# A change to a kernel

A Trainium2 kernel in raw Bass. Each change is traced through the code before it is run; then its result is given, and at the end why.

## The inputs

From the reference program:

~~~python
kernel_name = 'mk_recurrent_d2_jaxref_r8_6437e5'
~~~

The reference program's inputs, by name, type and shape:

~~~text
L0_attn_hidden_states: float32 [4, 1024, 256]
L0_attn_Wq: float32 [256, 256]
L0_attn_bq: float32 [256]
L0_attn_Wk: float32 [128, 256]
L0_attn_bk: float32 [128]
L0_attn_Wv: float32 [128, 256]
L0_attn_bv: float32 [128]
L0_attn_Wo: float32 [256, 256]
L0_attn_bo: float32 [256]
L0_attn_rand_matrix: float32 [8, 16]
L0_ffn_wg: float32 [8, 256]
L0_ffn_w1: float32 [8, 256, 352]
L0_ffn_w2: float32 [8, 176, 256]
L1_attn_Wq: float32 [256, 256]
L1_attn_bq: float32 [256]
L1_attn_Wk: float32 [256, 256]
L1_attn_bk: float32 [256]
L1_attn_Wv: float32 [256, 256]
L1_attn_bv: float32 [256]
L1_attn_Wo: float32 [256, 256]
L1_attn_bo: float32 [256]
L1_ffn_gate_w: float32 [16, 256]
L1_ffn_expert_gate_up: float32 [16, 352, 256]
L1_ffn_expert_down: float32 [16, 256, 176]
L1_ffn_shared_gate_up: float32 [1408, 256]
L1_ffn_shared_down: float32 [256, 704]
L1_ffn_shared_gate_vec: float32 [1, 256]
~~~

## The kernel

This version passes the check below. Parts that the changes do not touch are left out, as marked.

~~~python
from contextlib import ExitStack, contextmanager
import concourse.bass as bass
from concourse import mybir
F32 = mybir.dt.float32
F32R = mybir.dt.float32r
BF16 = mybir.dt.bfloat16
ALU = mybir.AluOpType
ACT = mybir.ActivationFunctionType
AX = mybir.AxisListType
P = 128
BATCH, SEQ, HID = 4, 1024, 256
TOKENS = BATCH * SEQ
TILES = TOKENS // P
KT = HID // P
CHUNK = 512
CHUNKS = TOKENS // CHUNK
TPC = CHUNK // P
# ... lines 18 to 24 stand in the diff
NEG = -1e30
ROUND = 1.5 * 2.0 ** 23
TWO_PI = 6.283185005187988
MID = 176
E0, TOP0 = 8, 2
E1, TOP1 = 16, 4
RW1 = E1 + 2
SHARED = 704
MIDS = -(-SHARED // P)
HALF = MID // 2
WU = 2 * MID
WE = KT * WU + 2 * HID
WT = 2 * KT * P + HID
SLOTS0, SLOTS1 = TOKENS * TOP0 // P + E0 - 1, TOKENS * TOP1 // P + E1 - 1
GH = 4
GROUPS = HEADS // GH
STRIP = 32
QK_TILES = 2 * HID // P
STACK = 4 * D
ROWS = STACK + 2
ROUNDS = GROUPS * BATCH
PADDED = 96
SPAN = SEQ // CHUNK
@contextmanager
def phase(nc, shared=None):
    if shared is not None:
        yield shared
        return
    with ExitStack() as ctx:
        ctx.callback(nc.all_engine_barrier)
        with nc.Block() as block:
            yield ctx, block
def new_semaphore(nc, ctx, name):
    handle = ctx.enter_context(nc.semaphore(name))
    ctx.callback(lambda: nc.gpsimd.sem_clear(handle))
    return handle
class Steps:
    def __init__(self, eng, sem):
        self.eng, self.sem, self.n, self.base = eng, sem, 0, 0
    def link(self, ins):
        self.n += 1
        ins.then_inc(self.sem, 1)
        self.eng.wait_ge(self.sem, self.base + self.n)
def three_passes(pe, out, w_hi, w_lo, x_hi, x_lo, kt, first=True, last=True, check=False):
    n = 0
    for k in range(kt):
        for w, x in ((w_hi, x_hi), (w_hi, x_lo), (w_lo, x_hi)):
            ins = pe.matmul(out, w(k), x(k), start=first and n == 0, stop=last and n == 3 * kt - 1,
                            skip_group_check=check)
            n += 1
    return ins
def tile_statistics(nc, ctx, tag, x_sb, mean_rstd):
# ... lines 77 to 83 left out
def standardise(nc, tag, mean_rstd, statistics, load=None, shared=None):
    LOADS = TILES // 4
    with phase(nc, shared) as (ctx, block):
        def sem(name):
            return new_semaphore(nc, ctx, f"{tag}_{name}")
        count, aggr_step = statistics(ctx)
        x_in = [sem(f"x_in{c}") for c in range(LOADS)] if load else []
        stats_done, root_done, mr_done = sem("stats_done"), sem("root_done"), sem("mr_done")
# ... lines 92 to 97 left out
        def _(dve):
            if load:
                for t in range(TILES):
                    dve.wait_ge(x_in[t // 4], 16)
                    count(dve, t)
            dve.wait_ge(aggr_step, TILES)
            ins = dve.tensor_scalar(mean_rstd[:, :, 1], mean_rstd[:, :, 1], EPS, None, ALU.add)
            ins.then_inc(stats_done, 1)
            dve.wait_ge(root_done, 1)
            dve.reciprocal(mean_rstd[:, :, 1], mean_rstd[:, :, 1]).then_inc(mr_done, 1)
            dve.wait_ge(mr_done, 1)
        @block.scalar
        def _(act):
            act.wait_ge(stats_done, 1)
            act.activation(mean_rstd[:, :, 1], mean_rstd[:, :, 1], ACT.Sqrt).then_inc(root_done, 1)
def split_weights(nc, tag, pairs, loads, scale=(), shared=None):
    with phase(nc, shared) as (ctx, block):
        w_in = new_semaphore(nc, ctx, f"{tag}_w_in")
        hi_done = new_semaphore(nc, ctx, f"{tag}_hi_done")
        lo_done = new_semaphore(nc, ctx, f"{tag}_lo_done")
        scaled = new_semaphore(nc, ctx, f"{tag}_scaled")
        @block.sync
        def _(sp):
            for dst, src in loads:
                sp.dma_start(dst, src).then_inc(w_in, 16)
        @block.vector
        def _(dve):
            dve.wait_ge(w_in, 16 * len(loads))
            for dst, src, factor in scale:
                dve.tensor_scalar(dst, src, factor, None, ALU.mult).then_inc(scaled, 1)
            if scale:
                dve.wait_ge(scaled, len(scale))
            for raw, hi, lo in pairs:
                dve.tensor_copy(hi, raw).then_inc(hi_done, 1)
            for n, (raw, hi, lo) in enumerate(pairs):
                dve.wait_ge(hi_done, n + 1)
                dve.tensor_tensor(lo, raw, hi.bitcast(F32), ALU.subtract).then_inc(lo_done, 1)
            if pairs:
                dve.wait_ge(lo_done, len(pairs))
def in_steps(eng, *stages, tiles=TILES, first=None):
    most = max(lag for lag, _ in stages)
    first = first or POS_TILES
    assert most <= first and first % POS_TILES == 0
    def step(n):
        for lag, stage in stages:
            if lag <= n < tiles + lag:
                stage(n - lag, (n - lag) % POS_TILES, (n - lag) // POS_TILES)
    for n in range(first):
        step(n)
    whole = tiles // POS_TILES
    with eng.Fori(first // POS_TILES, whole) as b:
        for i in range(POS_TILES):
            for lag, stage in stages:
                back = -(-(lag - i) // POS_TILES) if lag > i else 0
                stage(b * POS_TILES + (i - lag), (i - lag) % POS_TILES, b - back if back else b)
    for n in range(whole * POS_TILES, tiles + most):
        step(n)
def late(t, n):
    return not (isinstance(t, int) and t < n)
def tile_of(ap, t):
    return ap[:, bass.ds(t, 1), :].rearrange("p a n -> p (a n)")
def first_attention(nc, x_sb, rows, mean_rstd, empty, logits, wr, wqkv, bias, cos, sin, rblk, ident, o_dram, shared=None):
    NQ, NQK = HEADS * D, QK_HEADS * D
    NE = E0
    with phase(nc, shared) as (ctx, block):
        def sem(name):
            return new_semaphore(nc, ctx, f"fa_{name}")
        def sb(name, shape, dt=F32):
# ... lines 166 to 191 stand in the diff
            def keep(t, i, b):
                sp.wait_ge(xn_done, t + 1)
                sp.dma_start(tile_of(rows, t), xn[:, i % 2, :]).then_inc(kept[i % 2], 16)
            def store(t, i, b):
                seq = sp.snap(b) if not isinstance(b, int) else b
# ... lines 197 to 203 stand in the diff
        @block.vector
        def _(dve):
            def normalise(t, i, b):
                if late(t, 2):
                    dve.wait_ge(xT_done, t - 1)
                    dve.wait_ge(kept[i % 2], (t - i % 2) * 8)
                dve.tensor_scalar(xn[:, i % 2, :], tile_of(x_sb, t), mean_rstd[:, bass.ds(t, 1), 0],
                                  mean_rstd[:, bass.ds(t, 1), 1], ALU.subtract, ALU.mult).then_inc(xn_done, 1)
            def low_half(t, i, b):
                dve.wait_ge(hi_done, t + 1)
                dve.tensor_tensor(st_lo[:, i % 2, :], psT[i % 2][:, 0:HID], st_hi[:, i % 2, :].bitcast(F32), ALU.subtract)\
# ... lines 215 to 277 stand in the diff
                act.wait_ge(xT_done, t + 1)
                if late(t, 2):
                    act.wait_ge(logits_done, t - 1)
# ... lines 281 to 330 stand in the diff
                for half in range(2):
                    sin_i = sin[:, i, half * RF:half * RF + RF].unsqueeze(1).broadcast_to([P, QK_HEADS, RF])
                    other = (1 - half) * RF
                    pool.tensor_tensor(b3[:, :, half * RF:half * RF + RF], q3[:, :, other:other + RF], sin_i, ALU.mult)\
# ... lines 335 to 347 stand in the diff
                pe.wait_ge(xn_done, t + 1)
                if late(t, 2):
                    pe.wait_ge(lo_done, t - 1)
                for k in range(KT):
                    ins = pe.transpose(psT[i % 2][:, k * P:(k + 1) * P], xn[:, i % 2, k * P:(k + 1) * P], ident[:])
# ... lines 353 to 367 stand in the diff
                if late(t, 1):
                    pe.wait_ge(rotT_out, t)
                for k in range(NQK // P):
                    ins = pe.transpose(psR[:, k * P:(k + 1) * P], rot[:, i % 2, k * P:(k + 1) * P], ident[:])
                ins.then_inc(rotT_done, 1)
# ... lines 373 to 385 stand in the diff
    assert BUFS == TPC == QK_TILES
    NV = HID + RW1
    with phase(nc, shared) as (ctx, block):
        def sem(name):
            return new_semaphore(nc, ctx, f"ps_{name}")
        def sb(name, shape, dt=F32):
            return ctx.enter_context(nc.sbuf_tensor(f"ps_{name}", shape, dt))
        def ps(name, shape, n):
            return [ctx.enter_context(nc.psum_tensor(f"ps_{name}{i}", shape, F32)) for i in range(n)]
        xn = sb("xn", [P, 2, HID])
        st_hi, st_lo = sb("st_hi", [P, BUFS, HID], F32R), sb("st_lo", [P, BUFS, HID], F32R)
        v_st = sb("v_st", [P, BUFS, HEADS, STRIP])
        qk_hi, qk_lo = sb("qk_hi", [P, BUFS, CHUNK], F32R), sb("qk_lo", [P, BUFS, CHUNK], F32R)
        psT, psV, psK = ps("psT", [P, HID], 2), ps("psV", [P, CHUNK], 2), ps("psK", [P, CHUNK], BUFS)
        xn_done, xT_done, hi_done, lo_done, kept, v_done, v_out, logits_out, pads_done, qk_done, qkhi_out, qklo_out = (
            sem(x) for x in ("xn_done", "xT_done", "hi_done", "lo_done", "kept", "v_done", "v_out", "logits_out", "pads_done",
                             "qk_done", "qkhi_out", "qklo_out"))
        rows_kept = [sem(f"rows_kept{i}") for i in range(2)]
        saved = sem("saved")
        v_stored = [sem(f"v_stored{i}") for i in range(BUFS)]
        qk_stored = [sem(f"qk_stored{i}") for i in range(BUFS)]
        @block.vector
        def _(dve):
            def normalise(t, i, b):
                if late(t, 2):
                    dve.wait_ge(xT_done, t - 1)
                    dve.wait_ge(rows_kept[i % 2], (t - i % 2) * 8)
                dve.tensor_scalar(xn[:, i % 2, :], tile_of(x_sb, t), mean_rstd[:, bass.ds(t, 1), 0],
                                  mean_rstd[:, bass.ds(t, 1), 1], ALU.subtract, ALU.mult).then_inc(xn_done, 1)
            def low_half(t, i, b):
                dve.wait_ge(hi_done, t + 1)
                if late(t, BUFS):
                    dve.wait_ge(kept, (t - BUFS) * 2 + 2)
                    dve.wait_ge(v_done, t - (BUFS - 1))
                dve.tensor_tensor(st_lo[:, i % BUFS, :], psT[i % 2][:], st_hi[:, i % BUFS, :].bitcast(F32), ALU.subtract)\
                   .then_inc(lo_done, 1)
            def values(t, i, b):
                dve.wait_ge(v_done, t + 1)
                if late(t, BUFS):
                    dve.wait_ge(v_stored[i % BUFS], (t - i % BUFS) * 4)
                dve.tensor_tensor(v_st[:, i % BUFS, :, 0:D], psV[i % 2][:, 0:HID].rearrange("p (h d) -> p h d", d=D),
                                  bias_v[:].rearrange("p (h d) -> p h d", d=D), ALU.add).then_inc(v_out, 1)
            def qk_low_half(k, i, b):
                m = i % BUFS
                dve.wait_ge(qkhi_out, k + 1)
                if late(k, BUFS):
                    dve.wait_ge(qk_stored[m], (k - m) * 8)
                dve.scalar_tensor_tensor(qk_lo[:, m, :], psK[m][:], bias_qk[:, m:m + 1], qk_hi[:, m, :].bitcast(F32),
                                         ALU.add, ALU.subtract).then_inc(qklo_out, 1)
            dve.wait_ge(pads_done, 2 * BUFS)
            in_steps(dve, (0, normalise), (1, low_half), (2, values), (QK_LAG + 1, qk_low_half))
        @block.scalar
        def _(act):
            def high_half(t, i, b):
                act.wait_ge(xT_done, t + 1)
# ... lines 441 to 443 left out
                act.activation(st_hi[:, i % BUFS, :], psT[i % 2][:], ACT.Copy).then_inc(hi_done, 1)
            def keep_logits(t, i, b):
                act.wait_ge(v_out, t + 1)
                act.activation(tile_of(logits, t), psV[i % 2][:, HID:NV], ACT.Copy).then_inc(logits_out, 1)
# ... lines 448 to 453 left out
            def save(t, i, b):
# ... lines 455 to 457 left out
                for half, XT in enumerate((XT_hi, XT_lo)):
                    act.dma_start(xt_dram[half].rearrange("(b s) p k n -> b s p k n", s=SPAN)[bass.ds(b, 1), i // TPC]
                                  .rearrange("a p k n -> p (a k) n"), XT[:, :, bass.ds(t * P, CHUNK)].bitcast(F32)).then_inc(saved, 16)
            in_steps(act, (0, high_half), (QK_LAG, qk_high_half), (2, keep_logits), (QK_LAG + 1, save))
            act.wait_ge(saved, 32 * CHUNKS)
        @block.gpsimd
        def _(pool):
            for b in range(BUFS):
                pool.memset(v_st[:, b, :, D:D + 1], 1.0).then_inc(pads_done, 1)
                pool.memset(v_st[:, b, :, D + 1:STRIP], 0.0).then_inc(pads_done, 1)
            def keep(t, i, b):
                for done, st, XT in ((hi_done, st_hi, XT_hi), (lo_done, st_lo, XT_lo)):
                    pool.wait_ge(done, t + 1)
                    pool.tensor_copy(XT[:, :, bass.ds(t * P, P)], st[:, i % BUFS, :].rearrange("p (k n) -> p k n", k=KT))\
                        .then_inc(kept, 1)
            in_steps(pool, (0, keep))
        @block.tensor
        def _(pe):
            def transpose(t, i, b):
                pe.wait_ge(xn_done, t + 1)
                if late(t, 2):
                    pe.wait_ge(lo_done, t - 1)
                for k in range(KT):
                    ins = pe.transpose(psT[i % 2][:, k * P:(k + 1) * P], xn[:, i % 2, k * P:(k + 1) * P], ident[:])
                ins.then_inc(xT_done, 1)
            def values_and_logits(t, i, b):
                pe.wait_ge(lo_done, t + 1)
                if late(t, 2):
                    pe.wait_ge(logits_out, t - 1)
                three_passes(pe, psV[i % 2][:, 0:NV], lambda k: st_hi[:, i % BUFS, k * P:(k + 1) * P],
                             lambda k: st_lo[:, i % BUFS, k * P:(k + 1) * P], lambda k: w_vr[0][:, k, :],
                             lambda k: w_vr[1][:, k, :], KT).then_inc(v_done, 1)
            def features(k, i, b):
                m = i % BUFS
                if m == 0:
                    pe.wait_ge(kept, k * 2 + 2 * TPC)
                if late(k, BUFS):
                    pe.wait_ge(qklo_out, k - (BUFS - 1))
                chunk = bass.ds(k * P - m * P, CHUNK)
                three_passes(pe, psK[m][:], lambda j: w_qk[0][:, j, m * P:(m + 1) * P],
                             lambda j: w_qk[1][:, j, m * P:(m + 1) * P], lambda j: XT_hi[:, j, chunk],
                             lambda j: XT_lo[:, j, chunk], KT).then_inc(qk_done, 1)
            in_steps(pe, (0, transpose), (1, values_and_logits), (QK_LAG, features))
        @block.sync
        def _(sp):
            def store_v(t, i, b):
                sp.wait_ge(v_out, t + 1)
# ... lines 505 to 508 left out
            def store_qk(k, i, b):
                m = i % BUFS
                side, rows = m // KT, bass.ds(m % KT * P, P)
                first = i // TPC * CHUNK
                sp.wait_ge(qklo_out, k + 1)
                for half, st in enumerate((qk_hi, qk_lo)):
                    dst = qk_dram[half, side].rearrange("(b g) r n -> b (g r) n", g=GROUPS)[bass.ds(b, 1), rows, first:first + CHUNK]
                    sp.dma_start(dst.rearrange("a r n -> r (a n)"), st[:, m, :].bitcast(F32)).then_inc(qk_stored[m], 16)
            def keep_rows(t, i, b):
                sp.wait_ge(xn_done, t + 1)
                sp.dma_start(tile_of(x_sb, t), xn[:, i % 2, :]).then_inc(rows_kept[i % 2], 16)
            in_steps(sp, (0, keep_rows), (2, store_v), (QK_LAG + 1, store_qk))
            for i in range(2):
                sp.wait_ge(rows_kept[i], 8 * TILES)
            for b in range(BUFS):
                sp.wait_ge(v_stored[b], 16 * TILES // BUFS)
                sp.wait_ge(qk_stored[b], 32 * TILES // BUFS)
def route(nc, tag, logits, E, TOP, guard, NT, before, every, tile_ids, pos, wts, te, sig=None, shared=None):
    T = TILES
    with phase(nc, shared) as (ctx, block):
        def sem(name):
            return new_semaphore(nc, ctx, f"{tag}_{name}")
        def sb(name, shape, dt=F32):
            return ctx.enter_context(nc.sbuf_tensor(f"{tag}_{name}", shape, dt))
# ... lines 533 to 536 left out
        need, whole, more, ends, base = (sb(x, [P, E]) for x in ("need", "whole", "more", "ends", "base"))
        pos_f = sb("pos_f", [P, T, TOP])
        owner, owner_f = sb("owner", [1, NT, E]), sb("owner_f", [1, NT])
        psR = ctx.enter_context(nc.psum_tensor(f"{tag}_psR", [P, CHUNK], F32))
        steps, shifted, exp_done, gate_done, cum_done, prefix_done, rank_done, slots_done = (
            sem(x) for x in ("steps", "shifted", "exp_done", "gate_done", "cum_done", "prefix_done", "rank_done", "slots_done"))
        def over(x):
            return x.unsqueeze(2).broadcast_to([P, T, E])
# ... lines 545 to 549 left out
        def _(dve):
            s = Steps(dve, steps)
            s.link(dve.tensor_reduce(top[:, :], logits[:, :, 0:E], AX.X, ALU.max))
            dve.tensor_tensor(prob[:, :, :], logits[:, :, 0:E], over(top[:, :]), ALU.subtract).then_inc(shifted, 1)
            dve.wait_ge(exp_done, 1)
            s.link(dve.tensor_reduce(total[:, :], prob[:, :, :], AX.X, ALU.add))
            s.link(dve.reciprocal(total[:, :], total[:, :]))
            s.link(dve.tensor_tensor(left[:, :, :], prob[:, :, :], over(total[:, :]), ALU.mult))
            dve.wait_ge(rank_done, E)
            r3 = rank[:, :].unsqueeze(1).broadcast_to([P, T, E])
            for k in range(TOP):
                sk = same[k][:, :, :]
                s.link(dve.tensor_reduce(wts[:, :, k], left[:, :, :], AX.X, ALU.max))
                s.link(dve.tensor_tensor(sk, left[:, :, :], over(wts[:, :, k]), ALU.is_equal))
                s.link(dve.tensor_tensor(sk, sk, r3, ALU.mult))
                s.link(dve.tensor_reduce(one[:, :], sk, AX.X, ALU.max))
                s.link(dve.tensor_tensor(sk, over(one[:, :]), r3, ALU.is_equal))
                if k:
                    s.link(dve.tensor_tensor(used[:, :, :], same[0][:, :, :] if k == 1 else used[:, :, :], sk, ALU.add))
                if k < TOP - 1:
                    s.link(dve.scalar_tensor_tensor(left[:, :, :], sk, -4.0, left[:, :, :], ALU.mult, ALU.add))
            s.link(dve.tensor_copy(cum[:, :, :], used[:, :, :]))
            d = 1
            while d < T:
                pairs = cum[:, :, :].rearrange("p (a b) e -> p a b e", b=2 * d)
                ins = dve.tensor_tensor(pairs[:, :, d:2 * d, :], pairs[:, :, d:2 * d, :],
                                        pairs[:, :, d - 1:d, :].broadcast_to([P, T // (2 * d), d, E]), ALU.add)
# ... lines 577 to 639 left out
def sparse_experts(nc, tag, E, NT, te, w_hi, w_lo, xs_dram, ys_dram, ident, shared=None):
    XR, YR = 4, 4
    with phase(nc, shared) as (ctx, block):
        def sem(name):
            return new_semaphore(nc, ctx, f"{tag}_{name}")
        def sb(name, shape, dt=F32):
            return ctx.enter_context(nc.sbuf_tensor(f"{tag}_{name}", shape, dt))
        def ps(name):
            return [ctx.enter_context(nc.psum_tensor(f"{tag}_{name}{i}", [P, CHUNK], F32)) for i in range(2)]
# ... lines 649 to 652 left out
        psT, psU, psH, psY = ps("psT"), ps("psU"), ps("psH"), ps("psY")
        (xT_done, xhi_done, xlo_done, up_done, silu_done, h_done, hT_done, hhi_done, hlo_done, down_done, y_out) = (
            sem(x) for x in ("xT_done", "xhi_done", "xlo_done", "up_done", "silu_done", "h_done", "hT_done", "hhi_done", "hlo_done",
                             "down_done", "y_out"))
        x_in, stored = [sem(f"x_in{i}") for i in range(XR)], [sem(f"stored{i}") for i in range(YR)]
        @block.sync
        def _(sp):
# ... lines 660 to 665 left out
            def store(t, i, b):
# ... lines 667 to 674 left out
        def _(pe):
            def transpose(t, i, b):
# ... lines 677 to 679 left out
                for k in range(KT):
                    ins = pe.transpose(psT[i % 2][:, k * P:(k + 1) * P], xs[:, i % XR, k * P:(k + 1) * P], ident[:])
                ins.then_inc(xT_done, 1)
            def up(t, i, b):
# ... lines 684 to 688 left out
                for k in range(KT):
                    for x, w in ((x_hi, w_hi), (x_hi, w_lo), (x_lo, w_hi)):
                        ins = pe.matmul(psU[i % 2][:, 0:WU], x[:, i % 2, k * P:(k + 1) * P],
# ... lines 692 to 695 left out
            def transpose_h(t, i, b):
# ... lines 697 to 699 left out
                for k in range(2):
                    ins = pe.transpose(psH[i % 2][0:HALF, k * P:(k + 1) * P], h[:, i % 2, k * HALF:(k + 1) * HALF], ident[:])
                ins.then_inc(hT_done, 1)
            def down(t, i, b):
# ... lines 704 to 708 left out
                for k in range(2):
                    first = KT * WU + k * HID
                    for x, w in ((h_hi, w_hi), (h_hi, w_lo), (h_lo, w_hi)):
                        ins = pe.matmul(psY[i % 2][:, 0:HID], x[:, i % 2, k * P:(k + 1) * P],
# ... lines 713 to 761 left out
def gate_first(nc, tag, y_dram, pos, wts, got, x_sb, s_sb, x1_dram, count, shared=None):
    with phase(nc, shared) as (ctx, block):
        def sem(name):
            return new_semaphore(nc, ctx, f"{tag}_{name}")
# ... lines 766 to 768 left out
        first_done, comb_done, gate_done, mul_done, sum_done, stored = (
# ... lines 770 to 810 left out
def shared_and_gate(nc, tag, w_dram, xt_dram, y_dram, pos, wts, got, sig, x_dram, s_dram, out_dram, shared=None):
    NM = MIDS
    with phase(nc, shared) as (ctx, block):
        def sem(name):
            return new_semaphore(nc, ctx, f"{tag}_{name}")
        def sb(name, shape, dt=F32):
            return ctx.enter_context(nc.sbuf_tensor(f"{tag}_{name}", shape, dt))
# ... lines 818 to 826 left out
        psG, psU = ([ctx.enter_context(nc.psum_tensor(f"{tag}_{n}{i}", [P, CHUNK], F32)) for i in range(2)] for n in ("psG", "psU"))
        psY = [ctx.enter_context(nc.psum_tensor(f"{tag}_psY{i}", [P, TPC, HID], F32)) for i in range(2)]
        w_in = [sem(f"w_in{i}") for i in range(RAW)]
        xt_in, g_in, stored = ([sem(f"{n}{i}") for i in range(2)] for n in ("xt_in", "g_in", "stored"))
# ... lines 831 to 836 left out
        def _(sp):
            def features(g):
                if g >= 2:
                    sp.wait_ge(up_done, (g - 1) * NM)
                for half, X in enumerate((X_hi, X_lo)):
                    sp.dma_start(X[:, g % 2, :, :].bitcast(F32), xt_dram[half, g]).then_inc(xt_in[g % 2], 16)
# ... lines 843 to 847 left out
            def store(g):
# ... lines 849 to 872 left out
        def _(act):
# ... lines 874 to 888 left out
            def first(t):
# ... lines 890 to 959 left out
        def _(pe):
            def up(g, j):
# ... lines 962 to 968 left out
                for half, out in ((0, psG[b]), (1, psU[b])):
                    col = lambda k: (half * KT + k) * P
                    ins = three_passes(pe, out[:, :], lambda k: w_hi[:, j, col(k):col(k) + P], lambda k: w_lo[:, j, col(k):col(k) + P],
                                       lambda k: X_hi[:, g % 2, k, :], lambda k: X_lo[:, g % 2, k, :], KT)
                ins.then_inc(up_done, 1)
            def down(g, j):
# ... lines 975 to 978 left out
                for m in range(TPC):
                    ins = three_passes(pe, psY[g % 2][:, m, :], lambda k: h_hi[:, b, m * P:(m + 1) * P],
                                       lambda k: h_lo[:, b, m * P:(m + 1) * P],
                                       lambda k: w_hi[:, j, 2 * KT * P:WT], lambda k: w_lo[:, j, 2 * KT * P:WT], 1,
                                       first=j == 0 and m % 2 == 0, last=j == NM - 1, check=True)
# ... lines 984 to 992 left out
def causal_attention(nc, qk_dram, v_dram, ident, mask_qk, ident_b, m_dram, ao_dram, pos, rows, xs_dram, sent, shared=None):
    SLOTS = 3
    with phase(nc, shared) as (ctx, block):
        def sem(name):
            return new_semaphore(nc, ctx, f"ca_{name}")
        def sb(name, shape, dt=F32):
            return ctx.enter_context(nc.sbuf_tensor(f"ca_{name}", shape, dt))
        QS, KS = sb("QS", [PADDED, SLOTS, GH, SEQ], F32R), sb("KS", [PADDED, SLOTS, GH, SEQ], F32R)
        zero_rows = sb("zero_rows", [2, CHUNK])
        VA = sb("VA", [P, SLOTS, POS_TILES, GH * STRIP])
# ... lines 1003 to 1020 left out
        OT = sb("OT", [P, CHUNK])
# ... lines 1022 to 1025 left out
        psS = [ctx.enter_context(nc.psum_tensor(f"ca_psS{i}", [P, CHUNK], F32)) for i in range(SLOTS)]
        psO = ctx.enter_context(nc.psum_tensor("ca_psO", [P, CHUNK], F32))
# ... lines 1028 to 1045 left out
        def first(n):
# ... lines 1047 to 1121 left out
        def _(dve):
            def unit(n, slot, u):
# ... lines 1124 to 1127 left out
                dst = part[:, k0 // CHUNK, h0:h0 + nh, qt]
                dve.tensor_reduce(dst, psM[(slot * NU + u) % SLOTS][:, 0:nh * w].rearrange("p (h k) -> p h k", h=nh), AX.X, ALU.max)\
                   .then_inc(unit_out, 1)
            def whole(n):
# ... lines 1132 to 1197 left out
        def _(pe):
            def unit(n, slot, u):
# ... lines 1200 to 1204 left out
                for h in range(nh):
                    ins = pe.matmul(bank[:, h * w:(h + 1) * w], QS[:, slot, h0 + h, qt * P:(qt + 1) * P],
                                    KS[:, slot, h0 + h, k0:k0 + w], start=True, stop=not diag, skip_group_check=True)
                if diag:
                    m = min(w, 2 * P)
                    mask = mask_qk[:, 2 * P - m:2 * P].unsqueeze(1).broadcast_to([P, nh, m])
                    ins = pe.matmul(bank[:, 0:nh * w].rearrange("p (h k) -> p h k", h=nh)[:, :, w - m:w], ident_b[:, :], mask,
# ... lines 1212 to 1225 left out
            def values(n, slot, s):
# ... lines 1227 to 1233 left out
                for h in range(GH):
                    ins = pe.matmul(psO[STRIP * h:STRIP * (h + 1), off:CHUNK], VA[:, slot, kt, STRIP * h:STRIP * (h + 1)],
# ... lines 1236 to 1238 left out
            def transpose_out(n, c):
# ... lines 1240 to 1247 left out
                for q in range(TPC):
                    ins = pe.transpose(psX[:, q * P:(q + 1) * P], OT[:, q * P:(q + 1) * P], ident[:, :])
# ... lines 1250 to 1296 left out
def project_out(nc, tag, o_tile, keep, s_dram, ident, wo_dram, bo_dram, scale, E, w_dram, w_hi, w_lo, shared=None):
    with phase(nc, shared) as (ctx, block):
        def sem(name):
            return new_semaphore(nc, ctx, f"{tag}_{name}")
        def sb(name, shape):
            return ctx.enter_context(nc.sbuf_tensor(f"{tag}_{name}", shape, F32))
# ... lines 1303 to 1310 left out
        psT = [ctx.enter_context(nc.psum_tensor(f"{tag}_psT{i}", [P, HID], F32)) for i in range(2)]
# ... lines 1312 to 1315 left out
        stored = [sem(f"stored{i}") for i in range(BUFS)]
# ... lines 1317 to 1416 left out
    def empty(blank):
        wide = blank.shape[1] // HID
        pairs = []
        for xs, slots in zip(xs_dram, (SLOTS0, SLOTS1)):
            rows = xs.rearrange("(p t) n -> p t n", p=P)
            for t in range(0, slots, wide):
                n = min(wide, slots - t)
                pairs.append((rows[:, t:t + n, :].rearrange("p t n -> p (t n)"), blank[:, 0:n * HID]))
        return pairs
    with ExitStack() as top:
        def sb(ctx, name, shape, dt=F32):
            return ctx.enter_context(nc.sbuf_tensor(name, shape, dt))
        ident = sb(top, "ident", [P, P])
        mean_rstd = sb(top, "mean_rstd", [P, TILES, 2])
        logits = sb(top, "logits", [P, TILES, RW1])
        before, every = sb(top, "before", [P, P]), sb(top, "every", [P, P])
# ... lines 1433 to 1575 left out
~~~

## The check

Each version is built for the chip and then run in the instruction-level simulator with its race detector on. The run must end, and the outputs must be finite and agree with the reference within bounds. A version can fail by a data race, a semaphore race, a deadlock, NaN or inf, wrong values, a read of memory that it has not written, or a refusal by the build. The simulator fills memory that was never written with NaN and refuses most reads of bytes that still belong to an earlier tile. The race detector takes semaphore waits and drains, with what follows from them, as order. Queue order serves between TensorE's matmuls and transposes, except in the row-tile case below; on another engine it does not order a compute instruction's write after an earlier compute instruction's read, whatever the distance. It also counts as data races, when nothing orders them, two engines on one PSUM bank and 32-partition quadrant, reads included; two matmuls from different row tiles of one tiling mode into one bank and quadrant; and two Pool instructions in which different Q7 cores both read or both write the same 16 partitions, the cores being counted from each operand's start partition. A wait on an engine's compute instruction covers its earlier compute instructions. Most reads of SBUF or PSUM bytes last written under another tensor's name are refused, padding included.

## Change 1, to the kernel above

~~~diff
--- before.py
+++ after.py
@@ -18,7 +18,7 @@
 HEADS, D = 16, 16
 KV_HEADS = 8
 QK_HEADS = HEADS + KV_HEADS
-SHARE = (HEADS // KV_HEADS) / D
+SHARE = -2.0 * (HEADS // KV_HEADS) / D
 RF = D // 2
 POS_TILES = SEQ // P
 EPS = 1e-5
@@ -166,26 +166,28 @@
             return ctx.enter_context(nc.sbuf_tensor(f"fa_{name}", shape, dt))
         def ps(name, shape, n):
             return [ctx.enter_context(nc.psum_tensor(f"fa_{name}{i}", shape, F32)) for i in range(n)]
-        VBUFS = 8
+        BATCHED = 4
         xn = sb("xn", [P, 2, HID])
         st_hi, st_lo = sb("st_hi", [P, 2, HID], F32R), sb("st_lo", [P, 2, HID], F32R)
         qk, rot_a, rot_b, rot, sq, rotT = (sb(x, [P, 2, NQK]) for x in ("qk", "rot_a", "rot_b", "rot", "sq", "rotT"))
-        v = sb("v", [P, VBUFS, KV_HEADS * D])
-        n2, inv = sb("n2", [P, 2, QK_HEADS]), sb("inv", [P, 2, QK_HEADS])
-        arg, whole, feat = (sb(x, [P, 2, QK_HEADS, D]) for x in ("arg", "whole", "feat"))
-        qk_prod, av_prod = (sb(x, [P, 2, HEADS * KV_HEADS * D]) for x in ("qk_prod", "av_prod"))
+        v = sb("v", [P, TILES, KV_HEADS * D])
+        n2, inv = sb("n2", [P, POS_TILES, QK_HEADS]), sb("inv", [P, POS_TILES, QK_HEADS])
+        p_sb = sb("p_sb", [P, POS_TILES, QK_HEADS, RF])
+        turns, whole = (sb(x, [P, 2, QK_HEADS, RF]) for x in ("turns", "whole"))
+        apart = sb("apart", [P, 2, HEADS, KV_HEADS, RF])
+        weighed = sb("weighed", [P, 2, KV_HEADS, NQ])
         ones = sb("ones", [1, P], F32R)
         A = sb("A", [P, 2, HEADS, KV_HEADS])
         out = sb("out", [P, 2, NQ])
         blank = sb("blank", [P, 1024])
-        psT, psL, psQ = ps("psT", [P, CHUNK], 2), ps("psL", [P, CHUNK], 2), ps("psQ", [P, CHUNK], 2)
-        psR, psP = ps("psR", [P, CHUNK], 1)[0], ps("psP", [P, CHUNK], 1)[0]
-        names = ("xn_done", "xT_done", "hi_done", "lo_done", "logits_done", "logits_out", "qkv_done", "qk_out", "v_out",
-                 "rot_parts", "rot_done", "sq_done", "n2_done", "norm_done", "inv_part", "inv_done", "rotT_done", "rotT_out", "p_done",
-                 "arg_part", "arg_done", "feat_done", "prod_done", "A_done", "av_done", "out_done", "ones_done")
-        (xn_done, xT_done, hi_done, lo_done, logits_done, logits_out, qkv_done, qk_out, v_out, rot_parts, rot_done,
-         sq_done, n2_done, norm_done, inv_part, inv_done, rotT_done, rotT_out, p_done, arg_part, arg_done, feat_done, prod_done, A_done,
-         av_done, out_done, ones_done) = (sem(x) for x in names)
+        psT, psQ = ps("psT", [P, CHUNK], 2), ps("psQ", [P, CHUNK], 2)
+        psL, psR, psP, psO = (ps(x, [P, CHUNK], 1)[0] for x in ("psL", "psR", "psP", "psO"))
+        (xn_done, xT_done, hi_done, lo_done, logits_done, logits_out, qkv_done, qk_out, v_out, rot_parts, rot_done, sq_done, n2_done,
+         norm_done, norm_part, inv_done, rotT_done, rotT_out, p_done, p_out, turns_part, turns_done, apart_done, sine_done, sines_done, A_done, centred, weighed_done,
+         sums_done, out_done, ones_done) = (sem(x) for x in (
+             "xn_done", "xT_done", "hi_done", "lo_done", "logits_done", "logits_out", "qkv_done", "qk_out", "v_out", "rot_parts",
+             "rot_done", "sq_done", "n2_done", "norm_done", "norm_part", "inv_done", "rotT_done", "rotT_out", "p_done", "p_out", "turns_part", "turns_done",
+             "apart_done", "sine_done", "sines_done", "A_done", "centred", "weighed_done", "sums_done", "out_done", "ones_done"))
         kept, stored, emptied = [sem("kept0"), sem("kept1")], [sem("stored0"), sem("stored1")], sem("emptied")
         @block.sync
         def _(sp):
@@ -197,7 +199,7 @@
                 sp.wait_ge(out_done, t + 1)
                 sp.dma_start(o_dram[bass.ds(seq, 1), :, i * P:(i + 1) * P, :].rearrange("b h s d -> s (b h) d"),
                              out[:, i % 2, :].rearrange("p (h d) -> p h d", d=D)).then_inc(stored[i % 2], 16)
-            in_steps(sp, (1, keep), (5, store))
+            in_steps(sp, (1, keep), (11, store), first=16)
             for i in range(2):
                 sp.wait_ge(kept[i], 8 * TILES)
                 sp.wait_ge(stored[i], 8 * TILES)
@@ -215,63 +217,59 @@
                    .then_inc(lo_done, 1)
             def square_norm(t, i, b):
                 dve.wait_ge(sq_done, t + 1)
-                if late(t, 2):
-                    dve.wait_ge(norm_done, t - 1)
-                dve.tensor_reduce(n2[:, i % 2, :], sq[:, i % 2, :].rearrange("p (h d) -> p h d", d=D), AX.X, ALU.add)\
+                dve.tensor_reduce(n2[:, i, :], sq[:, i % 2, :].rearrange("p (h d) -> p h d", d=D), AX.X, ALU.add)\
                    .then_inc(n2_done, 1)
             def bounded_norm(t, i, b):
-                n = inv[:, i % 2, :]
-                dve.wait_ge(norm_done, t + 1)
-                dve.tensor_scalar(n, n, 1e-6, None, ALU.max).then_inc(inv_part, 1)
+                if i % BATCHED == BATCHED - 1:
+                    n = inv[:, i - BATCHED + 1:i + 1, :]
+                    dve.wait_ge(norm_done, t + 1)
+                    dve.tensor_scalar(n, n, 1e-6, None, ALU.max).then_inc(norm_part, BATCHED)
             def inverse_norm(t, i, b):
-                n = inv[:, i % 2, :]
-                dve.wait_ge(inv_part, t + 1)
-                dve.reciprocal(n, n).then_inc(inv_done, 1)
-            def sine_turns(t, i, b):
-                dve.wait_ge(p_done, t + 1)
+                if i % BATCHED == BATCHED - 1:
+                    n = inv[:, i - BATCHED + 1:i + 1, :]
+                    dve.wait_ge(norm_part, t + 1)
+                    dve.reciprocal(n, n).then_inc(inv_done, BATCHED)
+            def in_turns(t, i, b):
+                dve.wait_ge(p_out, t + 1)
                 dve.wait_ge(inv_done, t + 1)
                 if late(t, 2):
-                    dve.wait_ge(feat_done, t - 1)
-                p3 = psP[:, 0:QK_HEADS * RF].rearrange("p (h f) -> p h f", f=RF)
-                i3 = inv[:, i % 2, :].unsqueeze(2).broadcast_to([P, QK_HEADS, RF])
-                dve.scalar_tensor_tensor(arg[:, i % 2, :, 0:RF], p3, 0.15915494309189535, i3, ALU.mult, ALU.mult)\
-                   .then_inc(arg_part, 1)
-            def cosine_turns(t, i, b):
-                dve.wait_ge(arg_part, t * 3 + 1)
-                dve.tensor_scalar(arg[:, i % 2, :, RF:D], arg[:, i % 2, :, 0:RF], 0.25, None, ALU.add).then_inc(arg_part, 1)
+                    dve.wait_ge(apart_done, t - 1)
+                i3 = inv[:, i, :].unsqueeze(2).broadcast_to([P, QK_HEADS, RF])
+                dve.scalar_tensor_tensor(turns[:, i % 2, :, :], p_sb[:, i, :, :], 0.15915494309189535, i3, ALU.mult, ALU.mult)\
+                   .then_inc(turns_part, 1)
             def whole_turns(t, i, b):
-                dve.wait_ge(arg_part, t * 3 + 2)
-                dve.tensor_scalar(whole[:, i % 2, :, :], arg[:, i % 2, :, :], ROUND, ROUND, ALU.add, ALU.subtract)\
-                   .then_inc(arg_part, 1)
+                dve.wait_ge(turns_part, t * 2 + 1)
+                dve.tensor_scalar(whole[:, i % 2, :, :], turns[:, i % 2, :, :], ROUND, ROUND, ALU.add, ALU.subtract)\
+                   .then_inc(turns_part, 1)
             def fraction(t, i, b):
-                dve.wait_ge(arg_part, t * 3 + 3)
-                a = arg[:, i % 2, :, :]
-                dve.tensor_tensor(a, a, whole[:, i % 2, :, :], ALU.subtract).then_inc(arg_done, 1)
-            def qk_sums(t, i, b):
-                dve.wait_ge(prod_done, t + 1)
-                if late(t, 2):
-                    dve.wait_ge(av_done, t - 1)
-                dve.tensor_reduce(A[:, i % 2, :, :], qk_prod[:, i % 2, :].rearrange("p (h g d) -> p h g d", g=KV_HEADS, d=D),
-                                  AX.X, ALU.add).then_inc(A_done, 1)
-            def av_products(t, i, b):
+                dve.wait_ge(turns_part, t * 2 + 2)
+                a = turns[:, i % 2, :, :]
+                dve.tensor_tensor(a, a, whole[:, i % 2, :, :], ALU.subtract).then_inc(turns_done, 1)
+            def differences(t, i, b):
+                dve.wait_ge(turns_done, t + 1)
+                if late(t, 2):
+                    dve.wait_ge(A_done, t - 1)
+                q4 = turns[:, i % 2, 0:HEADS, :].unsqueeze(2).broadcast_to([P, HEADS, KV_HEADS, RF])
+                k4 = turns[:, i % 2, HEADS:QK_HEADS, :].unsqueeze(1).broadcast_to([P, HEADS, KV_HEADS, RF])
+                dve.tensor_tensor(apart[:, i % 2, :, :, :], q4, k4, ALU.subtract).then_inc(apart_done, 1)
+            def sine_sums(t, i, b):
+                dve.wait_ge(sines_done, t + 1)
+                if late(t, 2):
+                    dve.wait_ge(weighed_done, t - 1)
+                dve.tensor_reduce(A[:, i % 2, :, :], apart[:, i % 2, :, :, :], AX.X, ALU.add).then_inc(A_done, 1)
+            def centre(t, i, b):
                 dve.wait_ge(A_done, t + 1)
+                dve.tensor_scalar(A[:, i % 2, :, :], A[:, i % 2, :, :], RF / 2.0, None, ALU.subtract).then_inc(centred, 1)
+            def weigh(t, i, b):
+                dve.wait_ge(centred, t + 1)
                 dve.wait_ge(v_out, t + 1)
                 if late(t, 2):
-                    dve.wait_ge(out_done, t - 1)
-                v4 = v[:, i % VBUFS, :].rearrange("p (g d) -> p d g", d=D).unsqueeze(1).broadcast_to([P, HEADS, D, KV_HEADS])
-                a4 = A[:, i % 2, :, :].unsqueeze(2).broadcast_to([P, HEADS, D, KV_HEADS])
-                dve.tensor_tensor(av_prod[:, i % 2, :].rearrange("p (h d g) -> p h d g", d=D, g=KV_HEADS), a4, v4, ALU.mult)\
-                   .then_inc(av_done, 1)
-            def av_sums(t, i, b):
-                dve.wait_ge(av_done, t + 1)
-                if late(t, 2):
-                    dve.wait_ge(stored[i % 2], (t - i % 2) * 8)
-                dve.tensor_reduce(out[:, i % 2, :].rearrange("p (h d) -> p h d", d=D),
-                                  av_prod[:, i % 2, :].rearrange("p (h d g) -> p h d g", d=D, g=KV_HEADS), AX.X, ALU.add)\
-                   .then_inc(out_done, 1)
-            in_steps(dve, (1, low_half), (3, bounded_norm), (0, normalise), (3, inverse_norm), (5, qk_sums),
-                     (3, sine_turns), (5, av_products), (3, cosine_turns), (2, square_norm), (3, whole_turns), (5, av_sums),
-                     (3, fraction))
+                    dve.wait_ge(sums_done, t - 1)
+                v4 = tile_of(v, t).rearrange("p (g d) -> p g d", d=D).unsqueeze(2).broadcast_to([P, KV_HEADS, HEADS, D])
+                a4 = A[:, i % 2, :, :].rearrange("p h g -> p g h").unsqueeze(3).broadcast_to([P, KV_HEADS, HEADS, D])
+                dve.tensor_tensor(weighed[:, i % 2, :, :].rearrange("p g (h d) -> p g h d", d=D), a4, v4, ALU.mult)                   .then_inc(weighed_done, 1)
+            in_steps(dve, (1, low_half), (9, sine_sums), (0, normalise), (6, in_turns), (9, centre), (2, bounded_norm),
+                     (6, whole_turns), (9, weigh), (2, inverse_norm), (6, fraction), (1, square_norm), (7, differences), first=16)
         @block.scalar
         def _(act):
             def high_half(t, i, b):
@@ -281,50 +279,54 @@
                 act.activation(st_hi[:, i % 2, :], psT[i % 2][:, 0:HID], ACT.Copy).then_inc(hi_done, 1)
             def keep_logits(t, i, b):
                 act.wait_ge(logits_done, t + 1)
-                act.activation(tile_of(logits, t), psL[i % 2][:, 0:NE], ACT.Copy).then_inc(logits_out, 1)
+                act.activation(tile_of(logits, t), psL[:, 0:NE], ACT.Copy).then_inc(logits_out, 1)
             def take_qkv(t, i, b):
                 act.wait_ge(qkv_done, t + 1)
                 if late(t, 2):
                     act.wait_ge(rot_done, t - 1)
                 act.activation(qk[:, i % 2, :], psQ[i % 2][:, 0:NQK], ACT.Copy).then_inc(qk_out, 1)
-                if late(t, VBUFS):
-                    act.wait_ge(av_done, t - (VBUFS - 1))
-                act.activation(v[:, i % VBUFS, :], psQ[i % 2][:, NQK:], ACT.Copy).then_inc(v_out, 1)
+                if late(t, 2):
+                    act.wait_ge(n2_done, t - 1)
+                act.activation(sq[:, i % 2, :], psQ[i % 2][:, 0:NQK], ACT.Square).then_inc(sq_done, 1)
+                act.activation(tile_of(v, t), psQ[i % 2][:, NQK:], ACT.Copy).then_inc(v_out, 1)
             def keep_rotT(t, i, b):
                 act.wait_ge(rotT_done, t + 1)
                 if late(t, 2):
                     act.wait_ge(p_done, t - 1)
                 act.activation(rotT[:, i % 2, :], psR[:, 0:NQK], ACT.Copy).then_inc(rotT_out, 1)
+            def keep_p(t, i, b):
+                act.wait_ge(p_done, t + 1)
+                if late(t, POS_TILES):
+                    act.wait_ge(turns_done, t - (POS_TILES - 1))
+                act.activation(p_sb[:, i, :, :].rearrange("p h f -> p (h f)"), psP[:, 0:QK_HEADS * RF], ACT.Copy).then_inc(p_out, 1)
             def norm(t, i, b):
-                act.wait_ge(n2_done, t + 1)
-                if late(t, 2):
-                    act.wait_ge(arg_done, t - 1)
-                act.activation(inv[:, i % 2, :], n2[:, i % 2, :], ACT.Sqrt).then_inc(norm_done, 1)
-            def features(t, i, b):
-                act.wait_ge(arg_done, t + 1)
-                if late(t, 2):
-                    act.wait_ge(prod_done, t - 1)
-                act.activation(feat[:, i % 2, :, :], arg[:, i % 2, :, :], ACT.Sin, scale=TWO_PI).then_inc(feat_done, 1)
-            act.wait_ge(ones_done, 2)
-            for dst, src in empty(blank):
-                act.dma_start(dst, src).then_inc(emptied, 16)
-            in_steps(act, (0, high_half), (1, take_qkv), (1, keep_logits), (2, keep_rotT), (2, norm), (3, features))
-            act.wait_ge(emptied, 16 * len(empty(blank)))
+                if i % BATCHED == BATCHED - 1:
+                    some = slice(i - BATCHED + 1, i + 1)
+                    act.wait_ge(n2_done, t + 1)
+                    if late(t, POS_TILES):
+                        act.wait_ge(turns_done, t - (POS_TILES - 1))
+                    act.activation(inv[:, some, :], n2[:, some, :], ACT.Sqrt).then_inc(norm_done, BATCHED)
+            def sines(t, i, b):
+                s = apart[:, i % 2, :, :, :]
+                act.wait_ge(apart_done, t + 1)
+                act.activation(s, s, ACT.Sin, scale=TWO_PI / 2).then_inc(sine_done, 1)
+            def squares(t, i, b):
+                s = apart[:, i % 2, :, :, :]
+                act.wait_ge(sine_done, t + 1)
+                act.activation(s, s, ACT.Square).then_inc(sines_done, 1)
+            def take_out(t, i, b):
+                act.wait_ge(sums_done, t + 1)
+                if late(t, 2):
+                    act.wait_ge(stored[i % 2], (t - i % 2) * 8)
+                act.activation(out[:, i % 2, :], psO[:, 0:NQ], ACT.Copy).then_inc(out_done, 1)
+            in_steps(act, (0, high_half), (1, take_qkv), (8, sines), (1, keep_logits), (2, keep_rotT), (10, take_out), (8, squares),
+                     (3, keep_p), (2, norm), first=16)
         @block.gpsimd
         def _(pool):
-            def qk_products(t, i, b):
-                pool.wait_ge(feat_done, t + 1)
-                if late(t, 2):
-                    pool.wait_ge(A_done, t - 1)
-                q4 = feat[:, i % 2, 0:HEADS, :].unsqueeze(2).broadcast_to([P, HEADS, KV_HEADS, D])
-                k4 = feat[:, i % 2, HEADS:QK_HEADS, :].unsqueeze(1).broadcast_to([P, HEADS, KV_HEADS, D])
-                pool.tensor_tensor(qk_prod[:, i % 2, :].rearrange("p (h g d) -> p h g d", g=KV_HEADS, d=D), q4, k4, ALU.mult)\
-                    .then_inc(prod_done, 1)
             def rotate(t, i, b):
                 pool.wait_ge(qk_out, t + 1)
                 if late(t, 2):
                     pool.wait_ge(rotT_done, t - 1)
-                    pool.wait_ge(sq_done, t - 1)
                 q3, a3, b3 = (x[:, i % 2, :].rearrange("p (h d) -> p h d", d=D) for x in (qk, rot_a, rot_b))
                 cos_i = cos[:, i, :].unsqueeze(1).broadcast_to([P, QK_HEADS, D])
                 pool.tensor_tensor(a3, q3, cos_i, ALU.mult).then_inc(rot_parts, 1)
@@ -335,13 +337,9 @@
                         .then_inc(rot_parts, 1)
                 pool.wait_ge(rot_parts, t * 3 + 3)
                 pool.tensor_tensor(rot[:, i % 2, :], rot_a[:, i % 2, :], rot_b[:, i % 2, :], ALU.add).then_inc(rot_done, 1)
-                pool.wait_ge(rot_done, t + 1)
-                if late(t, 2):
-                    pool.wait_ge(n2_done, t - 1)
-                pool.tensor_tensor(sq[:, i % 2, :], rot[:, i % 2, :], rot[:, i % 2, :], ALU.mult).then_inc(sq_done, 1)
             pool.memset(ones[:].bitcast(F32), 1.0).then_inc(ones_done, 1)
             pool.memset(blank[:, :], 0.0).then_inc(ones_done, 1)
-            in_steps(pool, (4, qk_products), (1, rotate))
+            in_steps(pool, (1, rotate), first=16)
         @block.tensor
         def _(pe):
             def transpose(t, i, b):
@@ -353,15 +351,15 @@
                 ins.then_inc(xT_done, 1)
             def project(t, i, b):
                 pe.wait_ge(lo_done, t + 1)
-                if late(t, 2):
-                    pe.wait_ge(logits_out, t - 1)
+                if late(t, 1):
+                    pe.wait_ge(logits_out, t)
                 x = [lambda k: st_hi[:, i % 2, k * P:(k + 1) * P], lambda k: st_lo[:, i % 2, k * P:(k + 1) * P]]
                 if late(t, 2):
                     pe.wait_ge(v_out, t - 1)
                 three_passes(pe, psQ[i % 2][:], *x, lambda k: wqkv[0][:, k, :], lambda k: wqkv[1][:, k, :], KT, last=False)
                 pe.matmul(psQ[i % 2][:], ones[:], bias[0][:], start=False, stop=False)
                 pe.matmul(psQ[i % 2][:], ones[:], bias[1][:], start=False, stop=True).then_inc(qkv_done, 1)
-                three_passes(pe, psL[i % 2][:, 0:NE], *x, lambda k: wr[0][:, k, :], lambda k: wr[1][:, k, :], KT)\
+                three_passes(pe, psL[:, 0:NE], *x, lambda k: wr[0][:, k, :], lambda k: wr[1][:, k, :], KT)\
                     .then_inc(logits_done, 1)
             def transpose_rotated(t, i, b):
                 pe.wait_ge(rot_done, t + 1)
@@ -373,13 +371,20 @@
             def random_projection(t, i, b):
                 pe.wait_ge(rotT_out, t + 1)
                 if late(t, 1):
-                    pe.wait_ge(arg_part, t * 3 - 2)
+                    pe.wait_ge(p_out, t)
                 for k in range(NQK // P):
                     ins = pe.matmul(psP[:, k * 64:(k + 1) * 64], rotT[:, i % 2, k * P:(k + 1) * P], rblk[:],
                                     start=k == 0, stop=True, skip_group_check=True)
                 ins.then_inc(p_done, 1)
             pe.wait_ge(ones_done, 2)
-            in_steps(pe, (1, project), (0, transpose), (2, transpose_rotated), (2, random_projection))
+            def sum_groups(t, i, b):
+                pe.wait_ge(weighed_done, t + 1)
+                if late(t, 1):
+                    pe.wait_ge(out_done, t)
+                for g in range(KV_HEADS):
+                    ins = pe.matmul(psO[:, 0:NQ], ident[:], weighed[:, i % 2, g, :], start=g == 0, stop=g == KV_HEADS - 1)
+                ins.then_inc(sums_done, 1)
+            in_steps(pe, (1, project), (0, transpose), (2, transpose_rotated), (10, sum_groups), (3, random_projection), first=16)
 def project_second(nc, x_sb, mean_rstd, XT_hi, XT_lo, logits, w_qk, w_vr, bias_qk, bias_v, ident, qk_dram, v_dram, xt_dram, shared=None):
     BUFS = 4
     QK_LAG = 5
~~~

### Trace

1. Hunks in diff order.
   - `SHARE`: 2/16 becomes -2·2/16.
   - Allocation: `v` becomes [P, 32, 128]; `n2`, `inv` and `p_sb` get 8 slots; `turns`, `whole`, `apart` and `weighed` get 2. psL becomes one bank and psO is new. 31 semaphores.
   - sync: `store` lag 11, `first=16`.
   - DVE: norms batched by 4, turns, `differences`, `sine_sums`, `centre`, `weigh`.
   - ScalarE: `sq` from psQ, `keep_p`, batched `norm`, `sines`, `squares`, `take_out`. The loop over `empty(blank)`, its `ones_done` wait and its `emptied` wait go.
   - Pool: `qk_products` and the `sq` product go.
   - PE: psL and psP waits, `sum_groups`, lags.

2. Algebra. The old features were sin and cos of turns, so a score was Σ cos(2πΔ) over 8 features = 8 − 2Σ sin²(πΔ) = −2(Σ sin² − 4). `centre` subtracts `RF / 2.0` = 4 and the −2 is in `SHARE`. `sq` is taken before rotation, and a rotation keeps the norm. Fractions lie in ±0.5, differences in ±1, and `TWO_PI / 2` keeps the Sin argument within ±π. The use of `SHARE` lies in left-out lines.

3. Space. PSUM: psT 2 + psQ 2 + psL, psR, psP, psO = 8 banks, exactly full. SBUF per partition: out go 32 KiB of products, 9 KiB of features and 4 KiB of `v`; in come 16 (`v`), 8, 16, 6, 3 and 1.5 KiB. Growth is about 5 KiB and the total cannot be formed. The two tuples of 31 names agree in order.

4. `in_steps` with `first=16`. The largest lag is 11 ≤ 16; `Fori(2, 4)`. For lag 11, i=0: back = ceil(11/8) = 2, slot 5, t = 8b−11 = 8(b−2)+5. Consistent.

5. psL with one bank: project t waits `logits_out` ≥ t, so `keep_logits` t−1 has ended. psP: `pe.wait_ge(p_out, t)`. psO: `out_done` ≥ t. psQ: `v_out` ≥ t−1, and `v_out` follows both other ScalarE reads. No two engines meet on a bank.

6. Does `square_norm` lose its guard, with the `norm_done` wait removed? Tile 8 writes `n2` slot 0 at DVE step 9. In that step `bounded_norm(7)` comes earlier and waits `norm_done` ≥ 8, so the Sqrt over slots 4 to 7, and the one before it, have ended. Tile 12 is covered by `bounded_norm(11)` in step 13.

7. `inv`: norm at t=11 overwrites slots 0 to 3 after `turns_done` ≥ 4, so `in_turns` of tiles 0 to 3 is past. `in_turns(u)` at step u+6 needs `inv_done` ≥ u+1; the batch ends at most at u+3 and its reciprocal runs in step u+5. The increments of 4 match the waits. The Trainium skill's overview gives 1 as the compute increment; nothing shown says that the builder refuses 4.

8. `whole` and `turns` slots. Before `whole_turns(u)`, the DVE has run `differences(u-2)`, which waited `turns_done` ≥ u−1, so the read of `whole` by fraction u−2 has ended. `in_turns` waits `apart_done` ≥ t−1. `turns_part` counts 2 per tile: 2t+1, then 2t+2.

9. `apart`: `differences` t waits `A_done` ≥ t−1; Sin and Square are chained by `sine_done`; the reduce waits `sines_done`. `A`: `weighed_done` ≥ t−1 guards the rewrite, and `A_done` and `centred` chain the in-place steps. `weighed`: `sums_done` ≥ t−1. `out`: `stored[i % 2]` ≥ 16 at t=2. Each has its wait.

10. Pool: the removed `pool.wait_ge(rot_done, t + 1)` once ordered the reuse of `rot_a`. Now rotate t waits `rotT_done` ≥ t−1, and the PE's transpose t−2 waited `rot_done` ≥ t−1, so the add of t−2 has ended. The new rewrite of `sq` on ScalarE waits `n2_done` ≥ t−1.

11. Deadlock? In DVE step n, `bounded_norm(n-2)` needs ScalarE step n to its end. That step needs PE step n, which needs `low_half(n-1)` and `normalise(n)`, both earlier in DVE step n. It needs `differences(n-8)` from DVE step n−1, `weigh(n-10)` from step n−1 and `square_norm(n-2)` from step n−1. No cycle.

12. Operands: `weigh` has three free dims on each side, in SBUF; `sum_groups` multiplies fp32 by fp32 into 256 columns of one bank, start at g=0, stop at g=7. Legal.

13. The removed block:
   `for dst, src in empty(blank):`
   `    act.dma_start(dst, src).then_inc(emptied, 16)`.
   Who writes those bytes now? `empty` pairs every row of `xs_dram` of both layers (`zip(xs_dram, (SLOTS0, SLOTS1))`) with zeros of `blank`. Printed lines and hunks together show the whole of `first_attention` after the change: `blank` is still memset, `emptied` is still made, yet no DMA reads `blank` and `empty` is never called.

14. Are any rows left unwritten by tokens? SLOTS0 = 4096·2/128 + 7 = 71 tiles, 9088 rows; the routed copies number 8192. So at least 896 rows receive nothing, whatever the routing. SLOTS1 = 128 + 15 = 143 tiles, 18304 rows against 16384, leaving 1920. `sparse_experts` takes `xs_dram` and runs whole 128-row tiles over `xs`: `pe.transpose(psT[i % 2][:, k * P:(k + 1) * P], xs[:, i % XR, ...`. Its load lines are left out, but whole-tile transposes of the padded slots consume these rows.

15. Could another line zero them? The `empty` closure takes a `blank`, and among printed signatures only `first_attention` receives it. The lines after 1433 are left out, but a second emptying there would have made the removed one redundant; nothing printed shows one. `zero_rows` in `causal_attention` is only [2, CHUNK].

16. Weighing. The new waits hold; the riskiest rewrite, `n2`, is closed by `bounded_norm`. The lost zeroing is met on every schedule when the first layer's experts load tiles with padding rows. Forecast: a read of DRAM rows never written, which the simulator holds as NaN; a report as NaN on the way is the nearest alternative.

Verdict before the run: it reads memory that it has not written, or goes out of bounds (chance of passing: 14 in 100).

### Result

The version produced NaN or inf.

~~~text
NonfiniteError: xs0_scratch has 19456 nan elements, 59.375%
~~~

## Trying a fix

Steps 13 and 14 hold. `xs0_scratch` is the first layer's padded row store; 19456 / 0.59375 = 32768 = 128 · 256, one tile, in which 76 rows were never written. Restoring the zeroing DMAs and their closing wait supplies those rows.

~~~diff
--- before.py
+++ after.py
@@ -320,6 +320,10 @@
                     act.wait_ge(stored[i % 2], (t - i % 2) * 8)
                 act.activation(out[:, i % 2, :], psO[:, 0:NQ], ACT.Copy).then_inc(out_done, 1)
+            act.wait_ge(ones_done, 2)
+            for dst, src in empty(blank):
+                act.dma_start(dst, src).then_inc(emptied, 16)
             in_steps(act, (0, high_half), (1, take_qkv), (8, sines), (1, keep_logits), (2, keep_rotT), (10, take_out), (8, squares),
                      (3, keep_p), (2, norm), first=16)
+            act.wait_ge(emptied, 16 * len(empty(blank)))
         @block.gpsimd
         def _(pool):
~~~

The DMAs zero all rows of both stores after both memsets, and the `emptied` wait ends them before the phase's barrier, so later token rows land on top and padding reads zeros. `blank` and `emptied` still exist, so neither space nor semaphores grow. No new wait depends on the steps, so no cycle arises. The remaining risk is a second fault in values, since the use of `SHARE` is not printed; it weighs little. Chance of passing: 92 in 100.

The patched version passed the check.

The run confirms that the restored zeroing is enough for the whole check in the simulator; the patched version was not run on a chip. The patch cures the fault and keeps all of the new attention scheme; it gives up only the removal of the zeroing. That "later token rows land on top" rests on left-out lines. The start and end waits were not tested apart. The sync queue could probably issue the same DMAs, with the same two waits, but that version was not run.

## Why change 1 failed

The deciding rule is the check's: memory never written holds NaN. Before the change, ScalarE's queue sent zeros from `blank` to all slots of both `xs_dram` buffers. Its `ones_done` wait came before the first read of `blank`, and its `emptied` wait held the end of the phase until the zeros had landed, so padding rows held zeros.

Whether a chip would give wrong results is unclear: what its padding rows would hold is not shown, and the gather of expert outputs is left out.

The trace in hindsight. Step 13 decided it, by finding that no DMA reads `blank`; step 14 sized the gap, and 896 and 1920 recount correctly.

Step 16 ranked the form of the report wrongly: it forecast "a read of DRAM rows never written", and the message is a NaN count, the alternative that it placed second.

Steps 14 and 15 rested partly on left-out lines, namely the expert loads and those after 1433. The results settle that nothing else zeroes the rows that the message counts before they are read. The patched version keeps the new norms, waits, `then_inc(norm_part, BATCHED)` and lags, so its pass bears out the conclusions of steps 3 to 12 for the simulator only.

To carry over. When a rewrite of one phase drops a DMA loop that serves a later phase, check who else writes those DRAM bytes: here the padding rows of a routed buffer, counted as slots minus routed copies.
